# A change to a kernel

A Trainium2 kernel in raw Bass. Each change is traced through the code before it is run; then its result is given, and at the end why.

## The inputs

The reference program's inputs, by name, type and shape:

~~~text
L0_attn_a_hidden_states: float32 [16, 1024, 256]
L0_attn_a_Wq: float32 [256, 256]
L0_attn_a_Wk: float32 [256, 256]
L0_attn_a_Wv: float32 [256, 256]
L0_attn_a_Wb: float32 [256, 4]
L0_attn_a_conv_q_w: float32 [256, 4]
L0_attn_a_conv_k_w: float32 [256, 4]
L0_attn_a_conv_v_w: float32 [256, 4]
L0_attn_a_local_w: float32 [256, 7]
L0_attn_a_mid_w: float32 [256, 25]
L0_attn_a_r_w1: float32 [312, 624]
L0_attn_a_r_b1: float32 [624]
L0_attn_a_r_w2: float32 [624, 16]
L0_attn_a_r_b2: float32 [16]
L0_attn_a_mix_w: float32 [4, 64]
L0_attn_a_onorm_w: float32 [64]
L0_attn_a_Wo: float32 [256, 256]
L0_attn_b_w_qkv: float32 [768, 256]
L0_attn_b_w_out: float32 [256, 256]
L0_ffn_slot_init: float32 [64, 256]
L0_ffn_slot_scale: float32 [64, 1]
L0_ffn_w1: float32 [128, 512]
L0_ffn_b1: float32 [128]
L0_ffn_w2: float32 [64, 128]
L0_ffn_b2: float32 [64]
L0_ffn_gru_wih: float32 [768, 256]
L0_ffn_gru_whh: float32 [768, 256]
L0_ffn_gru_bih: float32 [768]
L0_ffn_gru_bhh: float32 [768]
L0_ffn_wv: float32 [256, 256]
L0_ffn_bv: float32 [256]
L0_ffn_wo: float32 [256, 256]
L0_ffn_bo: float32 [256]
L0_ffn_tau: float32 [1]
~~~

## The kernel

This version passes the check below. Parts that the changes do not touch are left out, as marked.

~~~python
from collections import namedtuple
from contextlib import ExitStack
import numpy as np
import concourse.bass as bass
from concourse import mybir
ALU = mybir.AluOpType
ACT = mybir.ActivationFunctionType
AX = mybir.AxisListType
F32 = mybir.dt.float32
BF16 = mybir.dt.bfloat16
P = 128
SEQS, L, D = 16, 1024, 256
T = L // P
HALVES = D // P
BANK = 512
NB = L // BANK
# ... lines 17 to 29 left out
SLOTS, FH, TOPK = 64, 128, 8
# ... lines 31 to 38 left out
    def settle(ins):
        count[0] += 1
        ins.then_inc(sem, 1)
        eng.wait_ge(sem, count[0])
# ... lines 43 to 52 left out
def clear(nc, s):
    nums = sorted(x.num for x in s)
    first = nums[0]
    for here, after in zip(nums, nums[1:] + [None]):
        if after != here + 1:
            nc.sync.sem_clear(range(first, here + 1))
            first = after
def setup(nc, w, k, ps, s, ones_rows):
    with ExitStack() as tmp:
        def sb(name, shape, dt=F32):
            return tmp.enter_context(nc.sbuf_tensor(name, shape, dt))
# ... lines 64 to 86 left out
        with nc.Block() as block:
# ... lines 88 to 131 left out
            def _(pool):
                nc.gpsimd.memset(mean64[:], 1.0 / SLOTS).then_inc(s.const, 1)
                nc.gpsimd.memset(k.mhalf[:], -0.5).then_inc(s.const, 1)
                nc.gpsimd.memset(k.xn[:, :, D:D + 1], 1.0).then_inc(s.const, 1)
# ... lines 136 to 140 left out
            def _(dve):
# ... lines 142 to 150 left out
                nc.vector.tensor_scalar(mixv[:, 0, :], mixv[:, 0, :], EPS, 1.0 / DH, ALU.add, ALU.mult).then_inc(s.mix_square, 1)
# ... lines 152 to 158 left out
                settle(nc.vector.tensor_scalar(tau[:, 1:2], tau[:, 2:3], 0.1, None, ALU.add))
# ... lines 160 to 169 left out
                nc.vector.tensor_tensor(k.hbias[:], ps[0:FH, 2, 0:1], b1[:], ALU.add).then_inc(s.prepared, 1)
                dve.wait_ge(s.pe, 4)
                settle(nc.vector.tensor_tensor(k.grz[:], ps[0:SLOTS, 3, 0:2 * D], bhh[:, 0:2 * D], ALU.add))
                settle(nc.vector.tensor_tensor(k.grz[:], k.grz[:], bih[:, 0:2 * D], ALU.add))
                settle(nc.vector.tensor_tensor(k.hn[:], ps[0:SLOTS, 4, 0:D], bhh[:, 2 * D:], ALU.add))
# ... lines 175 to 179 left out
                settle(nc.vector.tensor_tensor(k.bvo[:], ps[0:SLOTS, 7, 0:D], bo[:], ALU.add))
            @block.tensor
            def _(pe):
                pe.wait_ge(s.hs, 1)
                pe.wait_ge(s.const, 3)
                for a in range(HALVES):
                    last = nc.tensor.matmul(ps[:, 0, a:a + 1], k.hs[:, a * P:(a + 1) * P], mean64[:],
                                            start=(a == 0), stop=(a == HALVES - 1), skip_group_check=True)
                last.then_inc(s.pe, 1)
                for a in range(HALVES):
                    last = nc.tensor.transpose(ps[:, 1, a * SLOTS:(a + 1) * SLOTS], k.hs[:, a * P:(a + 1) * P],
                                               k.ident[0:SLOTS, 0:SLOTS])
# ... lines 192 to 211 left out
                                            start=(a == 0), stop=(a == HALVES - 1))
                last.then_inc(s.pe, 1)
    clear(nc, s)
# ... lines 215 to 221 stand in the diff
    settle(last)
    nc.vector.tensor_scalar(k.negm[:, pair], k.mv[:, pair, 0], -1.0, None, ALU.mult).then_inc(s.var, 1)
    nc.vector.tensor_scalar(k.vare[:, pair], k.mv[:, pair, 1], EPS, None, ALU.add).then_inc(s.var, 1)
def inverse_deviations(nc, k, s, pool):
    for u in range(T // 2):
        pair = slice(2 * u, 2 * u + 2)
        pool.wait_ge(s.var, 2 * (u + 1))
# ... lines 229 to 241 stand in the diff
    for u in range(T // 2):
# ... lines 243 to 249 stand in the diff
def turn_pe(nc, k, ps, s, pe, first, n):
    pe.wait_ge(s.xn_normed, (n + 1) * (BANK // P))
    for a in range(HALVES):
        for i in range(BANK // P):
            last = nc.tensor.transpose(ps[:, first + HALVES * n + a, i * P:(i + 1) * P],
                                       k.xn[:, n * (BANK // P) + i, a * P:(a + 1) * P], k.ident[:])
        last.then_inc(s.xn_turned, 1)
def turned_act(nc, k, ps, s, act, first, n):
    act.wait_ge(s.xn_turned, HALVES * n + 1)
    nc.scalar.activation(k.xnT[:, 0, n * BANK:(n + 1) * BANK], ps[:, first + HALVES * n, :], ACT.Copy)
def turned_dve(nc, k, ps, s, dve, first, n):
    dve.wait_ge(s.xn_turned, HALVES * n + 2)
    nc.vector.tensor_copy(k.xnT[:, 1, n * BANK:(n + 1) * BANK], ps[:, first + HALVES * n + 1, :])
def next_tokens(k):
    return k.qT[:].rearrange("p a l -> p (a l)").rearrange("p (t d) -> p t d", t=T)
def next_statistics(nc, k, s, settle, u):
    pair = slice(2 * u, 2 * u + 2)
    for t in (2 * u, 2 * u + 1):
        last = nc.vector.bn_stats(k.next_stats[:, t, :], k.x0[:, t, :])
    settle(last)
    for t in (2 * u, 2 * u + 1):
        last = nc.vector.bn_aggr(k.next_mv[:, t, :], k.next_stats[:, t, :])
    settle(last)
    nc.vector.tensor_scalar(k.next_negm[:, pair], k.next_mv[:, pair, 0], -1.0, None, ALU.mult).then_inc(s.next_var, 1)
    nc.vector.tensor_scalar(k.next_vare[:, pair], k.next_mv[:, pair, 1], EPS, None, ALU.add).then_inc(s.next_var, 1)
# ... lines 275 to 282 left out
def next_normalise_tile(nc, k, t):
    return nc.scalar.activation(next_tokens(k)[:, t, :], k.x0[:, t, :], ACT.Identity, bias=k.next_shift[:, t:t + 1],
                                scale=k.next_rstd[:, t:t + 1])
# ... lines 286 to 288 left out
def turn_next_pe(nc, k, ps, s, n):
    for a in range(HALVES):
        for i in range(BANK // P):
            last = nc.tensor.transpose(ps[:, NEXT[n][a], i * P:(i + 1) * P],
                                       next_tokens(k)[:, n * (BANK // P) + i, a * P:(a + 1) * P], k.ident[:])
# ... lines 294 to 302 left out
        last = nc.tensor.matmul(ps[:, KEY_BANKS[u], :], k.wk[:, c, a * P:(a + 1) * P], k.xnT[:, c, n * BANK:(n + 1) * BANK],
                                start=(c == 0), stop=(c == HALVES - 1))
# ... lines 305 to 309 left out
def key_tap_act(nc, k, s, act, a):
# ... lines 311 to 313 left out
    nc.scalar.activation(acc[:, a, :], k.pre[:, 0, a, 0:L], ACT.Copy, scale=k.cw[:, 1, a, 0:1])
# ... lines 315 to 351 left out
        both = flat.rearrange("p (s i j) -> p s i j", i=CHUNK, j=CHUNK)
# ... lines 353 to 362 left out
        last = nc.vector.tensor_tensor(X[:, rows, solved], X[:, rows, solved], product[:, rows, solved], ALU.add)
# ... lines 364 to 366 left out
def project_and_convolve(nc, k, m, rep, pre, A, TT, bounce, ps, s, lc, io, inverse_in):
# ... lines 368 to 377 left out
    TAPS = (1, 2, 0)
# ... lines 379 to 397 left out
    with nc.Block() as block:
# ... lines 399 to 453 left out
        def _(pe):
# ... lines 455 to 469 left out
            def sums_of_squares(i):
                pe.wait_ge(s.squared, HALVES * (i + 1))
                for n in range(NB):
                    for a in range(HALVES):
                        last = nc.tensor.matmul(ps[rows(2 * n + a), ROWS[i], :], k.ones2[:],
                                                sq[i][:, a, n * BANK:(n + 1) * BANK], start=(i == 1), stop=True,
                                                skip_group_check=True)
# ... lines 477 to 565 left out
        def _(act):
# ... lines 567 to 574 left out
            def first_tap(i, a):
                act.wait_ge(s.pre, ((i - 1) * HALVES + a + 1) * NB)
                nc.scalar.activation(accs[i][:, a, :], pre[:, i % 2, a, 0:L], ACT.Copy,
                                     scale=k.cw[:, TAPS[i], a, 0:1]).then_inc(s.tap, 1)
# ... lines 579 to 618 left out
            nc.scalar.activation(by_halves(m.beta[:]), picked(0, 1), ACT.Tanh, scale=0.5).then_inc(s.tanh, 1)
# ... lines 620 to 637 left out
            act.wait_ge(lc.summed, 1)
# ... lines 639 to 648 left out
        def _(dve):
# ... lines 650 to 666 left out
            nc.vector.tensor_scalar(by_halves(m.ss[:, 0, :]), picked(0, 0), 1e-12, None, ALU.add).then_inc(s.ss, 1)
# ... lines 668 to 681 left out
            def feature_sums(i, path):
                dve.wait_ge(lc.square, i + 1)
                nc.vector.tensor_reduce(early[:, :, 3 - i, :], m.ev[:].rearrange("p t (h d) -> p t h d", h=H), AX.X, ALU.add)\
                    .then_inc(lc.summed, 1)
# ... lines 686 to 691 left out
            nc.vector.tensor_scalar(by_halves(m.ss[:, 1, :]), picked(1, 0), 1e-12, None, ALU.add).then_inc(s.ss, 1)
            substitute(nc, dve, settle, tensors, range(CHUNK // 2, CHUNK - 1)).then_inc(lc.inverse, 1)
            feature_sums(1, m.mid_tm)
            dve.wait_ge(lc.summed, 2)
# ... lines 696 to 703 left out
def delta_rule(nc, k, m, A, TT, ps, s):
# ... lines 705 to 709 left out
    with ExitStack() as tmp:
        def sb(name, shape):
            return tmp.enter_context(nc.sbuf_tensor(name, shape, F32))
# ... lines 713 to 716 left out
        S = sb("dr_s", [P, HALVES, P])
# ... lines 718 to 722 left out
        def bank(b, n, first=0):
# ... lines 724 to 733 left out
        with nc.Block() as block:
            @block.gpsimd
            def _(pool):
# ... lines 737 to 739 left out
                for t0, _, _, _, _, t in steps:
                    if t0 < T:
                        if t0 >= 2:
                            pool.wait_ge(s.summed, t0 - 1)
# ... lines 744 to 754 left out
            def _(pe):
                def busy(n, start=False):
                    for _ in range(n):
                        nc.tensor.matmul(ps[:, ST, D:2 * D], k.identb[:, 0:P], k.identb[:, 0:D], start=start, stop=True,
                                         skip_group_check=True)
                for t0, t1, t2, t3, t4, t in steps:
# ... lines 761 to 808 left out
                    if t >= 0:
# ... lines 810 to 813 left out
                        for h in range(H):
                            last = nc.tensor.matmul(ps[:, KSU, D + h * DH:D + (h + 1) * DH], TT[:, t, h * P:(h + 1) * P],
                                                    r[:, b, h * DH:(h + 1) * DH], start=False, stop=True,
                                                    skip_group_check=True)
# ... lines 818 to 830 left out
                    if t >= 0:
                        busy(8 if t < 2 else 4, start=(t == 0))
                        pe.wait_ge(s.u, t + 1)
                        if t < T - 1:
                            for a in range(HALVES):
                                last = nc.tensor.matmul(ps[:, ST, a * P:(a + 1) * P], m.k_tm[:, t, a * P:(a + 1) * P],
                                                        u[:, b, a * P:(a + 1) * P], start=(t == 0 and a == 0), stop=False,
                                                        skip_group_check=True)
                            last.then_inc(s.s_ps, 1)
                        pe.wait_ge(s.attn, 2 * (t + 1))
                        for h in range(H):
                            last = nc.tensor.matmul(ps[:, O, h * DH:(h + 1) * DH], attnT[:, b, h * P:(h + 1) * P],
                                                    u[:, b, h * DH:(h + 1) * DH], start=False, stop=True,
                                                    skip_group_check=True)
# ... lines 845 to 870 left out
            def _(dve):
# ... lines 872 to 878 left out
                for t0, t1, t2, t3, t4, t in steps:
                    b = t % 2
                    if t >= 0:
# ... lines 882 to 885 left out
                        nc.vector.tensor_tensor(r[:, b, :], r[:, b, :], m.ev[:, t, :], ALU.add).then_inc(s.r, 1)
# ... lines 887 to 918 left out
                    if t0 < T:
                        dve.wait_ge(s.products, 3 * (t0 + 1))
                        dve.wait_ge(s.square, t0 + 1)
                        feature_sums(5, squares[:, t0 % 2], t0, 4).then_inc(s.summed, 1)
# ... lines 923 to 925 left out
            def _(act):
                act.wait_ge(s.zeroed, 2)
                def square_others(t):
                    if t >= 2:
                        act.wait_ge(s.summed, t - 1)
# ... lines 931 to 968 left out
def route(nc, k, m, ps, s):
    with ExitStack() as tmp:
        def sb(name, shape):
            return tmp.enter_context(nc.sbuf_tensor(name, shape, F32))
# ... lines 973 to 981 left out
        with nc.Block() as block:
            @block.scalar
            def _(act):
# ... lines 985 to 987 left out
                for n in range(NB):
                    for c in range(HC):
# ... lines 990 to 992 left out
                        nc.scalar.activation(h1T[0:rows, c, n * BANK:(n + 1) * BANK], ps[0:rows, 2 + u % 4, :], ACT.Silu,
                                             bias=k.rb1[0:rows, c:c + 1]).then_inc(s.h1, 1)
# ... lines 995 to 1072 left out
def mix_and_project(nc, k, m, ps, s):
    with ExitStack() as tmp:
        def sb(name, shape):
            return tmp.enter_context(nc.sbuf_tensor(name, shape, F32))
# ... lines 1077 to 1080 left out
        scale = sb("mi_scale", [P, T * H])
# ... lines 1082 to 1089 left out
        with nc.Block() as block:
            @block.gpsimd
            def _(pool):
                for n in range(NB):
                    cols = slice(n * GN, (n + 1) * GN)
                    pool.wait_ge(s.scale_in, n + 1)
                    nc.gpsimd.tensor_tensor(scale[:, cols], ms[:, cols], k.mhalf[:, 0:GN], ALU.pow).then_inc(s.scale, 1)
                inverse_deviations(nc, k, s, pool)
            @block.vector
            def _(dve):
# ... lines 1100 to 1105 left out
                for n in range(NB):
                    dve.wait_ge(s.summed, n + 1)
                    nc.vector.tensor_scalar(ms[:, n * GN:(n + 1) * GN], ps[:, SUMS + n, 0:GN], EPS * EPS, None,
                                            ALU.add).then_inc(s.scale_in, 1)
# ... lines 1110 to 1114 left out
                add_with_statistics(nc, k, s, dve, settle, lambda u: ps[:, 4 + u, :], base=k.x0)
                for n in range(NB):
                    turned_dve(nc, k, ps, s, dve, 0, n)
            @block.scalar
            def _(act):
                for n in range(NB):
                    for a in range(HALVES):
                        act.wait_ge(s.mixed, HALVES * n + a + 1)
                        nc.scalar.activation(sqT[:, a, half(n)], ps[:, HALVES * n + a, :], ACT.Square,
                                             scale=k.mixc[:, a:a + 1]).then_inc(s.square, 1)
                    for a in range(HALVES):
                        nc.scalar.activation(mT[:, a, half(n)], ps[:, HALVES * n + a, :], ACT.Copy).then_inc(s.kept, 1)
                for n in range(NB):
                    act.wait_ge(s.scale, n + 1)
                    nc.scalar.activation(of(wide, n), bc(scale[:, n * GN:(n + 1) * GN], DH), ACT.Copy).then_inc(s.wide, 1)
                normalise_and_turn(nc, k, ps, s, act, 0)
            @block.tensor
            def _(pe):
                def mix(n, some):
                    for i in some:
                        pe.wait_ge(s.part, PATHS * n + i + 1)
                        for a in range(HALVES):
                            for j in range(TN):
                                last = nc.tensor.matmul(ps[:, HALVES * n + a, j * P:(j + 1) * P],
                                                        paths[i][:, n * TN + j, a * P:(a + 1) * P], k.ident[:],
                                                        start=(i == 0 and j == 0), stop=(i == PATHS - 1),
                                                        skip_group_check=True)
                            if i == PATHS - 1:
                                last.then_inc(s.mixed, 1)
                def sum_squares(n):
                    for a in range(HALVES):
                        pe.wait_ge(s.square, HALVES * n + a + 1)
                        for j in range(TN):
                            t = n * TN + j
                            last = nc.tensor.matmul(ps[:, SUMS + n, j * H + 2 * a:j * H + 2 * a + 2],
                                                    sqT[:, a, t * P:(t + 1) * P], k.ones2[:, 0:2],
                                                    start=(a == 0 and j == 0), stop=True, skip_group_check=True)
                    last.then_inc(s.summed, 1)
                def spread_scale(n):
                    pe.wait_ge(s.wide, n + 1)
                    pe.wait_ge(s.kept, HALVES * (n + 1))
                    for a in range(HALVES):
                        for j in range(TN):
                            last = nc.tensor.matmul(ps[:, HALVES * n + a, j * P:(j + 1) * P],
                                                    wide[:, n * TN + j, a * P:(a + 1) * P], k.ident[:],
                                                    start=(j == 0), stop=True, skip_group_check=True)
                        last.then_inc(s.spread, 1)
                def project(n):
                    pe.wait_ge(s.ot, HALVES * (n + 1))
                    for t in range(n * TN, (n + 1) * TN):
                        for a in range(HALVES):
                            last = nc.tensor.matmul(ps[:, 4 + t // 2, (t % 2) * D:(t % 2 + 1) * D], oT[:, a, t * P:(t + 1) * P],
                                                    k.wo[:, a, :], start=(t % 2 == 0 and a == 0), stop=(a == HALVES - 1),
                                                    skip_group_check=True)
# ... lines 1169 to 1180 left out
                keep_warm(nc, k, ps[:, 2, :], 12)
                turn_pe(nc, k, ps, s, pe, 0, 1)
    clear(nc, s)
def slot_ffn(nc, k, ps, s, tag, io, store=None, load=None):
    with ExitStack() as tmp:
        def sb(name, shape):
            return tmp.enter_context(nc.sbuf_tensor(name, shape, F32))
# ... lines 1188 to 1193 left out
        alphaT = sb(f"{tag}_alphat", [SLOTS, L])
        alpha_sum = sb(f"{tag}_alpha_sum", [P, SLOTS])
# ... lines 1196 to 1198 left out
        wsum = sb(f"{tag}_wsum", [SLOTS, 1])
        giT = sb(f"{tag}_git", [P, HALVES, SLOTS])
        rz = sb(f"{tag}_rz", [SLOTS, 2 * D])
        new = sb(f"{tag}_new", [SLOTS, D])
# ... lines 1203 to 1208 stand in the diff
                for n in range(NB):
                    for c in range(HALVES):
                        last = nc.tensor.matmul(ps[:, n, :], k.w1x[:, c, :], k.xnT[:, c, n * BANK:(n + 1) * BANK],
                                                start=(c == 0), stop=(c == HALVES - 1))
                    last.then_inc(s.h_ps, 1)
                nc.tensor.matmul(ps[:, 2, :], k.ident[:], k.b2[:].unsqueeze(1).to_broadcast([P, T, SLOTS]),
                                 start=True, stop=False, skip_group_check=True)
                for t in range(T):
                    pe.wait_ge(s.h, t // (BANK // P) + 1)
                    last = nc.tensor.matmul(ps[:, 2, t * SLOTS:(t + 1) * SLOTS], hT[:, t * P:(t + 1) * P], k.w2T[:],
                                            start=False, stop=True, skip_group_check=True)
                last.then_inc(s.logits, 1)
                if store is None:
                    keep_warm(nc, k, ps[:, 7, :], 30)
                else:
                    for n in range(NB):
                        turn_next_pe(nc, k, ps, s, n)
                    keep_warm(nc, k, ps[:, 3, :], 3)
                    for u in range(HALVES):
                        project_key_pe(nc, k, ps, s, pe, u)
                    keep_warm(nc, k, ps[:, 3, :], 5)
                    pe.wait_ge(s.next_kept, HALVES * NB)
                pe.wait_ge(s.alpha, 1)
                for t in range(T):
                    for a in range(HALVES):
                        last = nc.tensor.matmul(ps[:, 6, a * SLOTS:(a + 1) * SLOTS], k.xn[:, t, a * P:(a + 1) * P],
                                                alpha[:, t, :], start=(t == 0 and a == 0), stop=(t == T - 1),
# ... lines 1236 to 1242 stand in the diff
                        last = nc.tensor.transpose(ps[0:SLOTS, 4 + n, i * P:(i + 1) * P],
                                                   alpha[:, n * (BANK // P) + i, :], k.ident[:])
                    last.then_inc(s.at_ps, 1)
                pe.wait_ge(s.git, 1)
                if store is not None:
# ... lines 1248 to 1251 left out
                last.then_inc(s.gates, 1)
                for a in range(HALVES):
                    last = nc.tensor.matmul(ps[0:SLOTS, 1, 0:D], giT[:, a, :], k.wihT[:, a, 2 * D:],
# ... lines 1255 to 1261 stand in the diff
                        project_key_pe(nc, k, ps, s, pe, u)
                pe.wait_ge(s.mem, 1)
                for a in range(HALVES):
# ... lines 1265 to 1270 stand in the diff
                                            start=(a == 0), stop=(a == HALVES - 1))
                last.then_inc(s.values_ps, 1)
# ... lines 1273 to 1280 stand in the diff
                    turn_pe(nc, k, ps, s, pe, 4, 0)
                    keep_warm(nc, k, ps[:, 6, :], 12)
                    turn_pe(nc, k, ps, s, pe, 4, 1)
                else:
                    keep_warm(nc, k, ps[:, 7, :], 8)
            @block.scalar
            def _(act):
                for n in range(NB):
                    act.wait_ge(s.h_ps, n + 1)
                    nc.scalar.activation(hT[:, n * BANK:(n + 1) * BANK], ps[:, n, :], ACT.Gelu,
                                         bias=k.hbias[:, 0:1]).then_inc(s.h, 1)
                if store is not None:
# ... lines 1293 to 1296 left out
                if store is not None:
# ... lines 1298 to 1300 left out
                for n in range(NB):
                    act.wait_ge(s.at_ps, n + 1)
                    nc.scalar.activation(alphaT[:, n * BANK:(n + 1) * BANK], ps[0:SLOTS, 4 + n, :],
                                         ACT.Copy).then_inc(s.alphat, 1)
                act.wait_ge(s.rz_in, 1)
                nc.scalar.activation(rz[:], rz[:], ACT.Tanh, scale=0.5).then_inc(s.rz, 1)
                act.wait_ge(s.n_in, 1)
                nc.scalar.activation(new[:], new[:], ACT.Tanh).then_inc(s.n, 1)
                if store is not None:
                    for u in range(HALVES, len(KEYS)):
# ... lines 1311 to 1317 stand in the diff
                def statistics_of_next(u):
                    if store is None:
                        dve.wait_ge(io.loaded, 16)
                        next_statistics(nc, k, s, settle, u)
# ... lines 1322 to 1333 left out
                settle(nc.vector.tensor_reduce(total[:], alpha[:], AX.X, ALU.add))
                settle(nc.vector.reciprocal(total[:], total[:]))
                nc.vector.tensor_tensor(alpha[:], alpha[:], bc(total[:], SLOTS), ALU.mult).then_inc(s.alpha, 1)
                dve.wait_ge(s.alpha, 1)
                nc.vector.tensor_reduce(alpha_sum[:], alpha[:].rearrange("p t n -> p n t"), AX.X, ALU.add)\
                    .then_inc(s.alpha_sum, 1)
# ... lines 1340 to 1346 stand in the diff
                nc.vector.scalar_tensor_tensor(rz[:], ps[0:SLOTS, 0, :], wsum[:, 0:1], k.grz[:], ALU.mult,
                                               ALU.add).then_inc(s.rz_in, 1)
                dve.wait_ge(s.gates, 2)
                settle(nc.vector.scalar_tensor_tensor(gates_n[:], ps[0:SLOTS, 1, 0:D], wsum[:, 0:1], k.bihn[:], ALU.mult,
                                                      ALU.add))
                dve.wait_ge(s.rz, 1)
                settle(nc.vector.scalar_tensor_tensor(mem[:], rz[:, 0:D], 1.0, k.hn[:], ALU.add, ALU.mult))
                nc.vector.tensor_tensor(new[:], gates_n[:], mem[:], ALU.add).then_inc(s.n_in, 1)
                settle(nc.vector.tensor_scalar(fresh[:], rz[:, D:2 * D], -0.5, 0.5, ALU.mult, ALU.add))
                settle(nc.vector.scalar_tensor_tensor(carried[:], rz[:, D:2 * D], 1.0, k.hs[:], ALU.add, ALU.mult))
                dve.wait_ge(s.n, 1)
                settle(nc.vector.tensor_tensor(mem[:], new[:], fresh[:], ALU.mult))
                nc.vector.tensor_tensor(mem[:], mem[:], carried[:], ALU.add).then_inc(s.mem, 1)
                statistics_of_next(1)
                dve.wait_ge(s.memt_ps, 1)
                nc.vector.tensor_copy(memT[:].rearrange("p a n -> p (a n)"), ps[:, 6, 0:HALVES * SLOTS]).then_inc(s.memt, 1)
                statistics_of_next(2)
                dve.wait_ge(s.values_ps, 1)
# ... lines 1365 to 1378 stand in the diff
                    next_deviations(nc, k, s, pool)
                    inverse_deviations(nc, k, s, pool)
                else:
                    nc.gpsimd.memset(k.pre[:, :, :, 0:3], 0.0).then_inc(s.padded, 1)
            @block.sync
            def _(sp):
                if store is None:
                    sp.dma_start(k.x0[:], load).then_inc(io.loaded, 16)
                else:
                    for n in range(NB):
                        half = slice(n * (T // NB), (n + 1) * (T // NB))
                        sp.wait_ge(s.x_out, (n + 1) * (T // 2 // NB))
                        sp.dma_start(store[:, half], k.x1[:, half]).then_inc(io.stored, 16)
    clear(nc, s)
GH = 4
AG = AH // GH
NBUF = 3
RING, RING_BANK, SUM_BANK = 3, 4, 7
# ... lines 1397 to 1400 left out
RATIO = float(AD) ** -0.5
# ... lines 1402 to 1413 left out
def max_ops_before(gs, most=AG * NOPS):
# ... lines 1415 to 1420 left out
    return next(gs for gs in range(AG * NSTEPS + 1) if max_ops_before(gs, AG * NOPS + TURN_LAG) >= half_ops(h) + TURN_LAG)
# ... lines 1422 to 1435 left out
    gs = next(gs for gs in range(AG * NSTEPS) if max_ops_before(gs + 1) > op)
    return slot_uses_before(gs) + op - max_ops_before(gs) if op >= max_ops_before(0) else op
OUT_STEP = end_step(AG * NB - 2) + 3
def softmax_attention(nc, k, ps, s, stacked, ones_rows):
    with ExitStack() as tmp:
        def sb(name, shape, dt=F32):
            return tmp.enter_context(nc.sbuf_tensor(name, shape, dt))
# ... lines 1443 to 1458 left out
        def slot_of(use):
            return ps[:, 2 * (use % 2):2 * (use % 2) + 2, :]
# ... lines 1461 to 1468 left out
        pe_use, dve_use = [0], [0]
        def take(pe):
            if pe_use[0] >= 2:
                pe.wait_ge(s.slot_free, pe_use[0] - 1)
            pe_use[0] += 1
            return slot_of(pe_use[0] - 1)
        def give(dve):
            dve_use[0] += 1
            dve.wait_ge(s.slot_ready, dve_use[0])
            return slot_of(dve_use[0] - 1)
        def max_pe(pe, first, end):
            for n in range(first, end):
# ... lines 1481 to 1519 left out
        def values_pe(pe, t):
            for c in range(HALVES):
                last = nc.tensor.matmul(ps[:, 4 + t // 2, (t % 2) * D:(t % 2 + 1) * D],
                                        k.xnT[:, c, t * P:(t + 1) * P], k.wqkvT[:, c, 2 * D:3 * D],
                                        start=(t % 2 == 0 and c == 0), stop=(c == HALVES - 1),
                                        skip_group_check=True)
# ... lines 1526 to 1560 left out
        def scores_pe(pe, gs, heads):
# ... lines 1562 to 1569 left out
            for j in heads:
                use = ring_use(gs, j)
                bank = ring_bank(use)
# ... lines 1573 to 1578 left out
        def exp_act(act, gs):
# ... lines 1580 to 1583 left out
            for j in range(GH):
                act.wait_ge(s.scores, gs * GH + j + 1)
                nc.scalar.activation(pt[:, gs % 2, j, off:BANK], ring_bank(ring_use(gs, j))[:, off:], ACT.Exp,
                                     scale=RATIO).then_inc(s.ring_out, 1)
# ... lines 1588 to 1593 left out
        def sums_pe(pe, gs):
# ... lines 1595 to 1602 left out
            for j in range(GH):
                last = nc.tensor.matmul(ps[2 * AD * j:2 * AD * j + AD + 1, SUM_BANK, off:BANK], va[:, kt, g * GH + j, :],
                                        pt[:, gs % 2, j, off:BANK], start=(kt == 0),
                                        stop=(kt == (n + 1) * (BANK // P) - 1), skip_group_check=True)
# ... lines 1607 to 1612 left out
        def turn_sums_pe(pe, h):
            pe.wait_ge(s.o_out, h + 1)
            slot = take(pe)
            for i in range(BANK // P):
                last = nc.tensor.transpose(slot[:, 0, i * P:(i + 1) * P], osb[:, i * P:(i + 1) * P], k.ident[:])
            last.then_inc(s.slot_ready, 1)
        def turn_sums_dve(dve, settle, h):
            g, n = h // NB, h % NB
            bank = give(dve)[:, 0, :].rearrange("p (i j c) -> p i j c", i=BANK // P, j=GH)
            dve.sem_inc(s.osb_turned, 1)
            settle(nc.vector.reciprocal(rec[:], bank[:, :, :, AD]))
            heads = otm[:].rearrange("p t (h d) -> p t h d", h=AH)
            nc.vector.tensor_tensor(heads[:, n * (BANK // P):(n + 1) * (BANK // P), g * GH:(g + 1) * GH, :],
                                    bank[:, :, :, 0:AD], bc(rec[:], AD), ALU.mult).then_inc(s.slot_free, 1)
        def turn_out_pe(pe, n, halves):
            slot = take(pe)
            for a in halves:
                for i in range(BANK // P):
                    last = nc.tensor.transpose(slot[:, a, i * P:(i + 1) * P],
                                               otm[:, n * (BANK // P) + i, a * P:(a + 1) * P], k.ident[:])
# ... lines 1633 to 1637 left out
        def project_out_pe(pe, slot, t, halves):
            i = t % (BANK // P)
            for a in halves:
                last = nc.tensor.matmul(slot[:, i // 2, (i % 2) * D:(i % 2 + 1) * D], oT[:, a, t * P:(t + 1) * P],
                                        k.woutT[:, a, :], start=(i % 2 == 0 and a == 0), stop=(a == HALVES - 1),
                                        skip_group_check=True)
            return last
        def add_out_dve(dve, settle, slot, u):
            xs = k.x1[:, 2 * u:2 * u + 2, :].rearrange("p t d -> p (t d)")
            dve.wait_ge(s.out, u + 1)
            settle(nc.vector.tensor_tensor(xs, xs, slot[:, u % 2, :], ALU.add))
        with nc.Block() as block:
# ... lines 1650 to 1667 left out
            def _(pe):
# ... lines 1669 to 1683 left out
                for gs in range(AG * NSTEPS):
                    first, end = max_ops_before(gs), max_ops_before(gs + 1)
                    middle = (first + end + 1) // 2
# ... lines 1687 to 1689 left out
                    max_pe(pe, first, middle)
# ... lines 1691 to 1696 left out
                    if gs == OUT_STEP:
                        pe.wait_ge(s.slot_free, pe_use[0])
                        turn_out_pe(pe, 0, range(HALVES))
                    if gs == OUT_STEP + 1:
                        pe.wait_ge(s.slot_free, pe_use[0])
                        slot = take(pe)
                    if gs in (OUT_STEP + 1, OUT_STEP + 2):
                        for t in range((gs - OUT_STEP - 1) * 2, (gs - OUT_STEP) * 2):
                            last = project_out_pe(pe, slot, t, range(HALVES))
                        last.then_inc(s.out, 1)
                    if gs == OUT_STEP + 2:
                        pe.sem_inc(s.slot_ready, 1)
                        turn_out_pe(pe, 1, range(1))
                    if gs == OUT_STEP + 4:
                        pe.wait_ge(s.slot_free, pe_use[0])
                        late_slot = take(pe)
                        for t in range(BANK // P, T):
# ... lines 1714 to 1720 stand in the diff
                    last = nc.tensor.transpose(ps[:, RING_BANK, i * P:(i + 1) * P],
                                               otm[:, BANK // P + i, P:2 * P], k.ident[:])
                last.then_inc(s.turned, 1)
                pe.wait_ge(s.ot1, 1)
                for t in range(BANK // P, T):
                    last = project_out_pe(pe, late_slot, t, range(1, HALVES))
                    if t % 2:
                        last.then_inc(s.out, 1)
                turn_pe(nc, k, ps, s, pe, RING_BANK, 0)
                keep_warm(nc, k, ps[:, SUM_BANK, :], 10)
                turn_pe(nc, k, ps, s, pe, RING_BANK, 1)
            @block.scalar
            def _(act):
# ... lines 1734 to 1738 left out
                for u in range(2 * HALVES * NB + 1):
                    if u < 2 * HALVES * NB:
                        act.wait_ge(s.qk_ps, u + 1)
                        nc.scalar.activation(part(u, 0), ps[:, u % 4, :], ACT.Copy).then_inc(s.first, 1)
# ... lines 1743 to 1752 left out
                act.wait_ge(s.third, 2 * HALVES * NB)
                for gs in range(AG * NSTEPS):
                    if gs in TURNS:
                        turn_max_act(act, TURNS[gs])
# ... lines 1757 to 1763 stand in the diff
                for u in range(2 * HALVES * NB):
                    i, a, n = unit(u)
                    dve.wait_ge(s.first, u + 1)
                    nc.vector.tensor_tensor(rest[:, u, :], ps[:, u % 4, :],
                                            parts[i][:, 0, a, n * BANK:(n + 1) * BANK], ALU.subtract).then_inc(s.rest, 1)
                max_dve(dve, 0, max_ops_before(0))
                for gs in range(AG * NSTEPS):
# ... lines 1771 to 1775 left out
                    if gs == OUT_STEP:
                        turn_out_dve(dve, 0, range(HALVES))
                    if gs == OUT_STEP + 2:
                        slot = give(dve)
                        for u in (0, 1):
                            add_out_dve(dve, settle, slot, u)
# ... lines 1782 to 1798 stand in the diff
                    a, low = g // 2, (g % 2) * GH * AD
                    sp.wait_ge((s.first, s.second, s.third)[which], done)
                    for dst, src, order in ((qs, parts[0], Q_PARTS), (ks, parts[1], K_PARTS)):
                        for c in range(NCOMB):
# ... lines 1803 to 1833 left out
COMMON = "dve var rstd xn_normed xn_turned"
# ... lines 1835 to 1837 left out
SEMS = {
    "io": "loaded stored",
    "pc": "padded proj pre tap conv silu squared rows_ps rows picked tanh ss gram a turned tm blocks_out unit rep0 rep1",
    "lc": "blocks square summed conv evac turned tm zeroed rnorm inverse inverse_out turned_out",
    "dr": "inverse_in zeroed products square summed d_products d_square d_summed at_ps at5 at6 y5_ps z "
          "x_ps x10 t01 t23 y6_ps y6 t_ps t6 kq attn ks r u_ps u s_ps state o o_out",
    "ro": "feats ft_ps ft h1_ps h1 partial_ps partial logits shifted exp",
    "mi": "part mixed square kept summed scale_in scale wide spread ot out",
    "ff": "h_ps h logits shifted exp alpha gathered alpha_sum weighed at_ps alphat git gates rz_in rz n_in n mem memt_ps memt "
          "values_ps values out x_out next_var next_rstd next_normed next_turned next_kept padded key_ps key_kept",
    "sa": "const ones first second third rest qk_ps v_ps v_out slot_ready slot_free merged split m_turned m_rows0 m_rows1 scores ring_out "
          "sums o_out osb_turned pool masked stacked_late out turned ot1",
}
def sequence(nc, k, ps, s, stacked, bounce, ones_rows, store, load):
    with ExitStack() as first:
        def sf(name, shape):
            return first.enter_context(nc.sbuf_tensor(name, shape, F32))
        paths = sf("paths", [P, PATHS, T, D])
        m = named(
# ... lines 1857 to 1859 left out
            feats=k.xn[:, :, 0:FEATS],
            k_tm=k.k_tm, ev=k.x1,
# ... lines 1862 to 1864 left out
        with ExitStack() as inner:
# ... lines 1866 to 1868 left out
            with nc.sbuf_tensor("rep", [P, GROUPS, PAD + L], F32) as rep:
# ... lines 1870 to 1875 left out
    slot_ffn(nc, k, ps, s["ff"], "ffb", s["io"], store=store)
def build(nc, w, y):
    with ExitStack() as ctx:
        def sb(name, shape, dt=F32):
            return ctx.enter_context(nc.sbuf_tensor(name, shape, dt))
        ps = ctx.enter_context(nc.psum_tensor("ps", [P, 8, BANK], F32))
        k = named(
# ... lines 1883 to 1889 left out
            ident=sb("ident", [P, P]), identb=sb("identb", [P, 4 * P], BF16),
# ... lines 1891 to 1901 left out
            x0=sb("x0", [P, T, D]), x1=sb("x1", [P, T, D]), xn=sb("xn", [P, T, D + 1]), xnT=sb("xnT", [P, HALVES, L]),
            stats=sb("stats", [P, T, 6]), mv=sb("mv", [P, T, 2]), vare=sb("vare", [P, T]), negm=sb("negm", [P, T]), shift=sb("shift", [P, T]), rstd=sb("rstd", [P, T]),
# ... lines 1904 to 1981 left out
~~~

## The check

Each version is built for the chip and then run in the instruction-level simulator with its race detector on. The run must end, and the outputs must be finite and agree with the reference within bounds. A version can fail by a data race, a semaphore race, a deadlock, NaN or inf, wrong values, a read of memory that it has not written, or a refusal by the build. The simulator fills memory that was never written with NaN and refuses most reads of bytes that still belong to an earlier tile. The race detector takes semaphore waits and drains, with what follows from them, as order. Queue order serves between TensorE's matmuls and transposes, except in the row-tile case below; on another engine it does not order a compute instruction's write after an earlier compute instruction's read, whatever the distance. It also counts as data races, when nothing orders them, two engines on one PSUM bank and 32-partition quadrant, reads included; two matmuls from different row tiles of one tiling mode into one bank and quadrant; and two Pool instructions in which different Q7 cores both read or both write the same 16 partitions, the cores being counted from each operand's start partition. A wait on an engine's compute instruction covers its earlier compute instructions. Most reads of SBUF or PSUM bytes last written under another tensor's name are refused, padding included.

## Change 1, to the kernel above

~~~diff
--- before.py
+++ after.py
@@ -215,7 +215,7 @@
 def norm_statistics(nc, k, s, settle, x, u):
     pair = slice(2 * u, 2 * u + 2)
     for t in (2 * u, 2 * u + 1):
-        last = nc.vector.bn_stats(k.stats[:, t, :], x[:, t, :])
+        last = nc.vector.bn_stats(k.stats[:, t, :], x[:, t % 2, :])
     settle(last)
     for t in (2 * u, 2 * u + 1):
         last = nc.vector.bn_aggr(k.mv[:, t, :], k.stats[:, t, :])
@@ -229,13 +229,19 @@
         nc.gpsimd.tensor_tensor(k.rstd[:, pair], k.vare[:, pair], k.mhalf[:, 0:2], ALU.pow).then_inc(s.rstd, 1)
         pool.wait_ge(s.rstd, 2 * u + 1)
         nc.gpsimd.tensor_tensor(k.shift[:, pair], k.rstd[:, pair], k.negm[:, pair], ALU.mult).then_inc(s.rstd, 1)
-def normalise_tile(nc, k, x, t):
-    return nc.scalar.activation(k.xn[:, t, 0:D], x[:, t, :], ACT.Identity, bias=k.shift[:, t:t + 1],
-                                scale=k.rstd[:, t:t + 1])
-def normalise_and_turn(nc, k, ps, s, act, first):
+def tokens_of(bank):
+    return bank.rearrange("p (t d) -> p t d", t=2)
+def residual_pe(nc, k, bank, u, start=False):
+    return nc.tensor.matmul(bank, k.ident[:], k.x1[:, 2 * u:2 * u + 2, :].rearrange("p t d -> p (t d)"), start=start,
+                            stop=not start, skip_group_check=True)
+def keep_tokens_dve(nc, k, s, dve, bank, u):
+    dve.wait_ge(s.xn_normed, 2 * u + 2)
+    nc.vector.tensor_copy(k.x1[:, 2 * u:2 * u + 2, :].rearrange("p t d -> p (t d)"), bank)
+def normalise_and_turn(nc, k, ps, s, act, first, summed={}):
     for t in range(T):
         act.wait_ge(s.rstd, 2 * (t // 2 + 1))
-        normalise_tile(nc, k, k.x1, t).then_inc(s.xn_normed, 1)
+        nc.scalar.activation(k.xn[:, t, 0:D], tokens_of(summed[t // 2])[:, t % 2, :] if t // 2 in summed else k.x1[:, t, :],
+                             ACT.Identity, bias=k.shift[:, t:t + 1], scale=k.rstd[:, t:t + 1]).then_inc(s.xn_normed, 1)
         if t in (T - 3, T - 1):
             turned_act(nc, k, ps, s, act, first, t // (T - 1))
 def add_with_statistics(nc, k, s, dve, settle, out, base=None):
@@ -243,7 +249,7 @@
         dve.wait_ge(s.out, u + 1)
         xs, old = (x[:, 2 * u:2 * u + 2, :].rearrange("p t d -> p (t d)") for x in (k.x1, base or k.x1))
         settle(nc.vector.tensor_tensor(xs, old, out(u), ALU.add))
-        norm_statistics(nc, k, s, settle, k.x1, u)
+        norm_statistics(nc, k, s, settle, k.x1[:, 2 * u:2 * u + 2, :], u)
 def keep_warm(nc, k, scratch, n):
     for _ in range(n):
         nc.tensor.matmul(scratch, k.identb[:, 0:P], k.identb[:], start=True, stop=True)
@@ -1203,6 +1209,8 @@
         mem = sb(f"{tag}_mem", [SLOTS, D])
         memT = sb(f"{tag}_memt", [P, HALVES, SLOTS])
         values = sb(f"{tag}_values", [SLOTS, D])
+        def out_bank(u):
+            return ps[:, (2, 3, 0, 1)[u], :]
         with nc.Block() as block:
             @block.tensor
             def _(pe):
@@ -1236,7 +1244,7 @@
                                                 skip_group_check=True)
                 last.then_inc(s.gathered, 1)
                 pe.wait_ge(s.alpha_sum, 1)
-                nc.tensor.matmul(ps[0:SLOTS, 3, 0:1], alpha_sum[:], k.xn[:, 0, D:D + 1], start=True,
+                nc.tensor.matmul(ps[0:SLOTS, 7, 0:1], alpha_sum[:], k.xn[:, 0, D:D + 1], start=True,
                                  stop=True).then_inc(s.weighed, 1)
                 for n in range(NB):
                     for i in range(BANK // P):
@@ -1255,7 +1263,10 @@
                                             start=(a == 0), stop=(a == HALVES - 1))
                 last.then_inc(s.gates, 1)
                 if store is None:
-                    keep_warm(nc, k, ps[:, 7, :], 16)
+                    residual_pe(nc, k, out_bank(0), 0, True)
+                    residual_pe(nc, k, out_bank(1), 1, True)
+                    pe.wait_ge(s.n_in, 1)
+                    residual_pe(nc, k, out_bank(2), 2, True)
                 else:
                     pe.wait_ge(s.alphat, NB)
                     for u in range(HALVES, len(KEYS)):
@@ -1265,6 +1276,8 @@
                     last = nc.tensor.transpose(ps[:, 6, a * SLOTS:(a + 1) * SLOTS], mem[:, a * P:(a + 1) * P],
                                                k.ident[0:SLOTS, 0:SLOTS])
                 last.then_inc(s.memt_ps, 1)
+                if store is None:
+                    residual_pe(nc, k, out_bank(3), 3, True)
                 pe.wait_ge(s.memt, 1)
                 for a in range(HALVES):
                     last = nc.tensor.matmul(ps[0:SLOTS, 7, 0:D], memT[:, a, :], k.wvo[:, a, :],
@@ -1273,8 +1286,9 @@
                 pe.wait_ge(s.values, 1)
                 for t in range(T):
                     pe.wait_ge(s.alphat, t // (BANK // P) + 1)
-                    last = nc.tensor.matmul(ps[:, t // 2, (t % 2) * D:(t % 2 + 1) * D], alphaT[:, t * P:(t + 1) * P],
-                                            values[:], start=(t % 2 == 0), stop=True, skip_group_check=True)
+                    last = nc.tensor.matmul(out_bank(t // 2)[:, (t % 2) * D:(t % 2 + 1) * D], alphaT[:, t * P:(t + 1) * P],
+                                            values[:], start=(t % 2 == 0 and store is not None), stop=True,
+                                            skip_group_check=True)
                     if t % 2:
                         last.then_inc(s.out, 1)
                 if store is None:
@@ -1311,7 +1325,7 @@
                         keep_key_act(nc, k, ps, s, act, u)
                         key_tap_act(nc, k, s, act, u - HALVES)
                 if store is None:
-                    normalise_and_turn(nc, k, ps, s, act, 4)
+                    normalise_and_turn(nc, k, ps, s, act, 4, {u: out_bank(u) for u in range(T // 2)})
             @block.vector
             def _(dve):
                 settle = chain_of(dve, s.dve)
@@ -1340,7 +1354,7 @@
                 dve.wait_ge(s.gathered, 1)
                 nc.vector.tensor_copy(giT[:].rearrange("p a n -> p (a n)"), ps[:, 6, 0:HALVES * SLOTS]).then_inc(s.git, 1)
                 dve.wait_ge(s.weighed, 1)
-                settle(nc.vector.tensor_scalar(wsum[:], ps[0:SLOTS, 3, 0:1], 1e-8, None, ALU.add))
+                settle(nc.vector.tensor_scalar(wsum[:], ps[0:SLOTS, 7, 0:1], 1e-8, None, ALU.add))
                 settle(nc.vector.reciprocal(wsum[:], wsum[:]))
                 statistics_of_next(0)
                 dve.wait_ge(s.gates, 1)
@@ -1365,14 +1379,18 @@
                 nc.vector.tensor_tensor(values[:], ps[0:SLOTS, 7, 0:D], k.bvo[:], ALU.add).then_inc(s.values, 1)
                 statistics_of_next(3)
                 if store is None:
-                    add_with_statistics(nc, k, s, dve, settle, lambda u: ps[:, u, :])
+                    for u in range(T // 2):
+                        dve.wait_ge(s.out, u + 1)
+                        norm_statistics(nc, k, s, settle, tokens_of(out_bank(u)), u)
                     for n in range(NB):
+                        for u in (2 * n, 2 * n + 1):
+                            keep_tokens_dve(nc, k, s, dve, out_bank(u), u)
                         turned_dve(nc, k, ps, s, dve, 4, n)
                 else:
                     for u in range(T // 2):
                         dve.wait_ge(s.out, u + 1)
                         xs = k.x1[:, 2 * u:2 * u + 2, :].rearrange("p t d -> p (t d)")
-                        nc.vector.tensor_tensor(xs, xs, ps[:, u, :], ALU.add).then_inc(s.x_out, 1)
+                        nc.vector.tensor_tensor(xs, xs, out_bank(u), ALU.add).then_inc(s.x_out, 1)
             @block.gpsimd
             def _(pool):
                 if store is None:
@@ -1714,7 +1732,9 @@
                             project_out_pe(pe, late_slot, t, range(1))
                         pe.sem_inc(s.slot_ready, 1)
                 sums_pe(pe, AG * NSTEPS - 1)
+                residual_pe(nc, k, late_slot[:, 0, :], 2)
                 turn_sums_pe(pe, AG * NB - 1)
+                residual_pe(nc, k, late_slot[:, 1, :], 3)
                 pe.wait_ge(s.slot_free, pe_use[0])
                 pe.wait_ge(s.ring_out, ring_use(AG * NSTEPS - 1, GH - 1) + 1)
                 for i in range(BANK // P):
@@ -1757,7 +1777,8 @@
                     exp_act(act, gs)
                 act.wait_ge(s.turned, 1)
                 nc.scalar.activation(oT[:, 1, BANK:L], ps[:, RING_BANK, :], ACT.Copy).then_inc(s.ot1, 1)
-                normalise_and_turn(nc, k, ps, s, act, RING_BANK)
+                late_slot = slot_of(pe_use[0] - 2)
+                normalise_and_turn(nc, k, ps, s, act, RING_BANK, {u: late_slot[:, u % 2, :] for u in (2, 3)})
             @block.vector
             def _(dve):
                 settle = chain_of(dve, s.dve)
@@ -1782,17 +1803,20 @@
                         dve.sem_inc(s.slot_free, 1)
                         turn_out_dve(dve, 1, range(1))
                     if gs in (OUT_STEP + 3, OUT_STEP + 4):
-                        norm_statistics(nc, k, s, settle, k.x1, gs - OUT_STEP - 3)
+                        u = gs - OUT_STEP - 3
+                        norm_statistics(nc, k, s, settle, k.x1[:, 2 * u:2 * u + 2, :], u)
                     if gs == OUT_STEP + 4:
                         late_slot = give(dve)
                         dve.sem_inc(s.slot_free, 1)
                 sums_dve(dve, AG * NB - 1)
                 turn_sums_dve(dve, settle, AG * NB - 1)
                 for u in (2, 3):
-                    add_out_dve(dve, settle, late_slot, u)
-                    norm_statistics(nc, k, s, settle, k.x1, u)
-                for n in range(NB):
-                    turned_dve(nc, k, ps, s, dve, RING_BANK, n)
+                    dve.wait_ge(s.out, u + 1)
+                    norm_statistics(nc, k, s, settle, tokens_of(late_slot[:, u % 2, :]), u)
+                turned_dve(nc, k, ps, s, dve, RING_BANK, 0)
+                for u in (2, 3):
+                    keep_tokens_dve(nc, k, s, dve, late_slot[:, u % 2, :], u)
+                turned_dve(nc, k, ps, s, dve, RING_BANK, 1)
             @block.sync
             def _(sp):
                 def stack(g, which, cols, done):
~~~

### Trace

1. Hunks in order.
- `norm_statistics` indexes `x[:, t % 2, :]`, so callers pass a two-token view.
- New helpers: `tokens_of`; `residual_pe` (ident times `k.x1` into a bank); `keep_tokens_dve` (bank to `k.x1` after `s.xn_normed`). `normalise_and_turn` takes a `summed` map.
- `add_with_statistics` passes a slice of `k.x1`.
- `slot_ffn`: `out_bank` = (2, 3, 0, 1); the weight sum moves from bank 3 to bank 7, with its DVE read. With `store is None`, 16 warm matmuls become residuals, there is a new wait on `s.n_in`, the output matmuls drop `start`, ACT reads the banks, and DVE takes statistics from the banks and copies later.
- `softmax_attention`: two residuals into `late_slot`; ACT uses `slot_of(pe_use[0] - 2)`; the DVE tail is reordered.

2. Indexing of `norm_statistics`. Printed callers pass `k.x1[:, 2 * u:2 * u + 2, :]`, `tokens_of(out_bank(u))` and `tokens_of(late_slot[:, u % 2, :])`. For u=0, t=0,1 gives 0,1; for u=3, t=6,7 gives 0,1. Each view is [128, 2, 256]. `k.stats[:, t, :]` keeps the full t. The mix call still goes through `add_with_statistics`, whose ACT side gets `summed={}` and reads `k.x1`, written and settled there. Consistent.

3. Legality. `residual_pe` has a [128,128] fp32 stationary operand and 512 fp32 moving columns into one 2 KiB bank. ACT reads fp32 PSUM into SBUF; DVE `bn_stats` and `tensor_copy` each take one PSUM input. The PSUM page of the Trainium skill allows these reads. Pool still reads only `k.vare`, `k.negm` and `k.rstd`. No new SBUF tensor appears.

4. Bank 7 as weight sum, `store is None`. Does anything overwrite it before DVE reads it? PE writes 30 warm matmuls to bank 7, then `ps[0:SLOTS, 7, 0:1]`, in PE order. The next bank-7 write is the values matmul, after `pe.wait_ge(s.memt, 1)`. DVE settles its `wsum` read before producing `rz_in`, hence before `memt`. The deleted `keep_warm(nc, k, ps[:, 7, :], 16)` would have collided with that read, and it is gone.

5. Bank 7 with `store` set. Could a turned token or key still sit there? `pe.wait_ge(s.next_kept, HALVES * NB)` precedes the gather, which covers the next-token banks. The key banks are not printed. The first two keys are issued while `keep_warm` uses bank 3; the `if store is not None:` lines before the gates fit keys in 0 and 1, and `pe.wait_ge(s.alphat, NB)` before the later keys fits 4 and 5. That is inference, so this stays an open point; no printed line shows a clash on bank 7.

6. Residuals in the first feed-forward call. Are banks 2, 3, 0, 1 free at those points?
- Bank 2 held logits. PE has passed `s.alpha` and `s.git`; `alpha` is DVE's product of the whole softmax, so the logits reads are finished.
- Bank 3 has no printed reader left on this path.
- Bank 0: the gate read produces `rz_in`. PE waits `s.n_in` >= 1, and DVE increments that later in its stream; a wait covers earlier DVE instructions.
- Bank 1: the `gates_n` read is settled before `n_in`, and its residual comes later still.

The new wait cannot cycle: `n_in` needs `gates` 2, already incremented by PE, and ACT's `rz`, which needs `rz_in` and, earlier in ACT's stream, `at_ps`, also already incremented by PE.

7. Accumulation bits. `residual_pe(..., True)` sets start over all 512 columns and all four quadrants. Between it and the output, PE writes only banks 6 and 7 on this path. Then t=0 adds columns 0:256 of bank 2 and t=1 adds 256:512, both with start false; t=4 goes to bank 0 and t=7 to bank 1. Each bank holds x1 plus output. With `store` set, t=0,2,4,6 start their banks as before, and DVE reads the same `out_bank(u)`.

8. Readers of those banks. DVE waits `s.out` >= u+1, while PE writes other banks. `bn_stats` is settled before `var`; Pool waits `var` 2(u+1); ACT waits `rstd` 2(t//2+1). So ACT enters bank u after DVE's statistics. For the second DVE read, `keep_tokens_dve` waits `xn_normed` >= 2u+2: 2 for u=0, 6 for u=2, 8 for u=3, that is, after both ACT tiles. ACT and DVE never meet in one bank.

9. Writing `k.x1` back. PE read it in the residuals; DVE has waited `s.out` = 4, incremented by later PE matmuls, so write after read is ordered. ACT no longer reads these tokens from `k.x1`. No other reader is printed in that block.

10. Progress at the end of that block. ACT normalises t=0..5, then `turned_act` n=0 waits `xn_turned` 1. PE gives 1 and 2 after `xn_normed` >= 4. DVE keeps u=0,1 (2, 4), then takes turned n=0 at 2; u=2 needs 6, reached before ACT's first turn. u=3 needs 8, from t=7, which precedes ACT's second turn. No cycle.

11. Attention, `late_slot`. PE's first half uses t=4..7: i=0 starts bank 0 of the slot, i=1 fills its other half, and i=2,3 do likewise in bank 1. All 512 columns have their bits set. The residuals for u=2 and 3 add with start false, then half a=1 adds. PE order holds these together. Could another user of the slot interfere? `turn_sums_pe` takes the next use, the other pair of banks, and DVE reads the late slot only after `s.out` 3 or 4. The residual reads `k.x1` tokens 4..7, which now change only in `keep_tokens_dve`, after `s.out`.

12. ACT's `slot_of(pe_use[0] - 2)`. With late use U, the final sum turn takes U+1, and a further take U+2 would land on the late banks before they are consumed. With one take after it the counter is U+2, so the index is U. The tensor body stands before the scalar body, so the counter is final if bodies are traced in order. The takes in left-out lines are not visible; only parity matters to `slot_of`.

13. Attention tail on DVE. Statistics for u=2,3 read separate banks; ACT reads follow through `rstd` 6 and 8. `turned_dve` n=0 needs `xn_turned` 2, which PE gives after its projections. `keep_tokens_dve` then waits 6 and 8. For t=0..3, ACT reads `k.x1`, where `add_out_dve` settled it. DVE's last writes are followed by the block's end, after which the next stage reads `k.x1`.

14. Weighing. No printed line yields a fault. The riskiest access is the second DVE read of a bank that ACT normalises from, closed by `dve.wait_ge(s.xn_normed, 2 * u + 2)`. The remaining doubt is unprinted key banks against bank 7. The forecast is a pass.

Verdict before the run: it passes the check (chance of passing: 86 in 100).

### Result

The version passed the check. It also gave the right result on a Trainium2 chip.

## Why change 1 passed

A near version failed with a data race:

~~~text
PsumBankConflict: PSUM bank conflict (core 0): PE WRITE(ps) and the earlier DVE READ(ps) both use PSUM bank 3, partitions 0-31, and nothing orders them: the earlier instruction is DVE instruction #364 and engine PE is only synchronized with DVE instructions through #363.
Prior Instruction I-2841 : DVE TensorScalarPtr wait:S[ff_weighed]>=1 out=[dt.float32@ffa_wsum_set:[[1, 64], [1, 1]]] in=[dt.float32@ps_set+1536:[[4096, 64], [1, 1]], 0.00000001] op0=AluOpType.add reverse0=False op1=AluOpType.bypass reverse1=False apply_transpose=False is_tensor_scalar_addr=False is_scalar_tensor_tensor=False is_tensor_tensor_scan=False negate_second_output=False  update:S[common0_dve]++1
[cut]
~~~

From that version to this one:

~~~diff
--- before.py
+++ after.py
@@ -1245,5 +1245,5 @@
                 last.then_inc(s.gathered, 1)
                 pe.wait_ge(s.alpha_sum, 1)
-                nc.tensor.matmul(ps[0:SLOTS, 3, 0:1], alpha_sum[:], k.xn[:, 0, D:D + 1], start=True,
+                nc.tensor.matmul(ps[0:SLOTS, 7, 0:1], alpha_sum[:], k.xn[:, 0, D:D + 1], start=True,
                                  stop=True).then_inc(s.weighed, 1)
                 for n in range(NB):
@@ -1355,5 +1355,5 @@
                 nc.vector.tensor_copy(giT[:].rearrange("p a n -> p (a n)"), ps[:, 6, 0:HALVES * SLOTS]).then_inc(s.git, 1)
                 dve.wait_ge(s.weighed, 1)
-                settle(nc.vector.tensor_scalar(wsum[:], ps[0:SLOTS, 3, 0:1], 1e-8, None, ALU.add))
+                settle(nc.vector.tensor_scalar(wsum[:], ps[0:SLOTS, 7, 0:1], 1e-8, None, ALU.add))
                 settle(nc.vector.reciprocal(wsum[:], wsum[:]))
                 statistics_of_next(0)
~~~

The easiest place to break is bank 3. `residual_pe(nc, k, out_bank(1), 1, True)` writes it, since `out_bank(1)` is bank 3. PE's last printed wait on DVE before that write is `pe.wait_ge(s.git, 1)`; `pe.wait_ge(s.n_in, 1)` comes only after it.

In the near version the weight sum still lay in bank 3. DVE reads it after the `giT` copy that increments `s.git`. The message names that read, DVE #364 at `ps_set+1536` (3 x 512, so bank 3), and says PE is ordered only through #363, likely the `giT` copy. The printed part of the message does not identify the PE write. The kernel before the change passed with the same read in bank 3, and this residual is the only bank 3 write that the change puts ahead of `pe.wait_ge(s.n_in, 1)`, so it is this residual.

Moving the sum and its read to `ps[0:SLOTS, 7, 0:1]` leaves bank 3 without that reader. Bank 7 is safe on this path because the change also removes `keep_warm(nc, k, ps[:, 7, :], 16)`. PE's next write there, the values matmul, follows `pe.wait_ge(s.memt, 1)`, and DVE settles the read before `memt`.

In the kernel before the change the early write to bank 3 was absent: on this path the next printed PE write there was the output matmul, after `pe.wait_ge(s.values, 1)`.

The deciding rule, two engines on one bank and quadrant needing order, stands in the message and on the Trainium skill's PSUM page. The chip run gave the right result.

The trace in hindsight. Step 4 decided it, by following bank 7 to `s.memt` and seeing that the removed warm matmuls would have collided; step 6 adds that bank 3 has no printed reader left. Step 14 ranked another access as riskiest, although the near version broke on bank 3.

Step 7 is false in "PE writes only banks 6 and 7 on this path": after bank 2's residual, PE also writes the residuals in banks 3, 0 and 1. Each of the four banks gets only its own residual, so its conclusion stands. Step 3 is false in "Pool still reads only `k.vare`, `k.negm` and `k.rstd`": `inverse_deviations` also reads `k.mhalf`, which the change does not touch, so nothing follows from it.

Step 5's key banks and step 6's account of `alpha` rest partly on left-out lines. The pass settles the bank 7 doubt for the simulated run.

To carry over. When a change adds an earlier TensorE write to a PSUM bank, list the other engines' reads still pending in that bank and check that a wait before the write covers the last one, not just an earlier instruction on that engine. When data moves to another bank, recheck the writes in its new bank too.
